# A change to a kernel

A Trainium2 kernel in raw Bass. Each change is traced through the code before it is run; then its result is given, and at the end why.

## The inputs

From the reference program:

~~~python
kernel_name = 'mk_decoder_preln_d1_seqx_r4_d2cd27'
~~~

The reference program's inputs, by name, type and shape:

~~~text
x: float32 [16, 256, 256]
ctx_2048: float32 [16, 256, 512]
mask_BxS2_fk1: float32 [16, 256]
L0_attn_w_qkv: float32 [1024, 256]
L0_attn_w_gated: float32 [512, 256]
L0_attn_w_proj: float32 [256, 512]
L0_attn_decay: float32 [8]
L0_xattn_W_src: float32 [512, 512]
L0_xattn_b_src: float32 [512]
L0_xattn_W_tgt: float32 [256, 256]
L0_xattn_b_tgt: float32 [256]
L0_xattn_W_out: float32 [256, 512]
L0_xattn_b_out: float32 [256]
L0_ffn_rw1: float32 [256, 256]
L0_ffn_rb1: float32 [256]
L0_ffn_rw2: float32 [256, 8]
L0_ffn_rb2: float32 [8]
L0_ffn_ew1: float32 [8, 256, 512]
L0_ffn_eb1: float32 [8, 512]
L0_ffn_ew2: float32 [8, 512, 256]
L0_ffn_eb2: float32 [8, 256]
~~~

## The kernel

This version passes the check below. Parts that the changes do not touch are left out, as marked.

~~~python
import concourse.bass as bass
from concourse import mybir
from contextlib import ExitStack
B, T, D, CTX = 16, 256, 256, 512
P = 128
NT = B * T // P
TPB = T // P
KD, KC = D // P, CTX // P
NH = 8
DV = 512 // NH
DH = D // NH
HPG = P // DH
KV = 512 // P
E, H = 8, 512
KH = H // P
SC = T + P
EPS = 1e-5
BANK = 512
NEG = -1e30
R_ITEMS = (["dve"] * 4 + ["act"] * 3 + ["dve"] * 5 + ["act"] + ["dve"] * 4 + ["dve"] * 3 + ["act"]
# ... lines 21 to 30 stand in the diff
TOPK = 2
CAP = B * T + P
FT = (TOPK * B * T + E * (P - 1)) // P
FT += -FT % 4
CONSTS = 17
EARLY = 4
ROWS = E * CAP + P
C_ID, C_W, C_E, ROW = D, D + 1, D + 3, D + 4
SCALE = DH ** -0.5
def previous(items, n, ring):
    m = n - ring
    if m < 0:
# ... lines 43 to 45 left out
def build(nc, x, ctxT, maskrow, maskcol, wqkT, wvT, wgT, wpT, decay, wsT, bsk, bsv, wtT, bt, woT, bo,
# ... lines 47 to 55 left out
    with ctx:
# ... lines 57 to 111 left out
        xa = s1("xa", [P, TPB, D])
        xr = s1("xr", [P, TPB, D])
# ... lines 114 to 121 left out
        ctx_raw = s1("ctx_raw", [P, KC, T])
        ctx_sb = s1("ctx_sb", [P, 2, KC, T], f32r)
# ... lines 124 to 127 left out
        v2 = s1("v2", [P, TPB, D])
# ... lines 129 to 147 left out
        mcol = s1("mcol", [P, NT])
# ... lines 149 to 153 left out
        before = s1("before", [P, P], bf16)
# ... lines 155 to 208 left out
        x_filled = sem("x_filled")
        r_by_act = sem("r_by_act")
        r_by_dve = sem("r_by_dve")
        x_by_act = sem("x_by_act")
# ... lines 213 to 215 left out
        x_by_dve = sem("x_by_dve")
# ... lines 217 to 232 left out
        ctx_hi = sem("ctx_hi")
# ... lines 234 to 239 left out
        bvo_in = sem("bvo_in")
# ... lines 241 to 253 left out
        xa_used = sem("xa_used")
# ... lines 255 to 290 left out
        ctx_in = sem("ctx_in")
# ... lines 292 to 296 left out
        xn_s = [sem(f"xn{n}") for n in range(3)]
# ... lines 298 to 300 left out
        x_all_ = {"act": X_ITEMS.count("act"), "dve": X_ITEMS.count("dve")}
        z_all = {"act": Z_ITEMS.count("act"), "dve": Z_ITEMS.count("dve")}
        r_by = {"act": r_by_act, "dve": r_by_dve}
        x_by = {"act": x_by_act, "dve": x_by_dve}
# ... lines 305 to 307 left out
        def x_read(b, n):
            return x_by[X_ITEMS[n]], (b + 1) * x_all_[X_ITEMS[n]] + X_ITEMS[:n + 1].count(X_ITEMS[n])
# ... lines 310 to 315 left out
        def x_item(b, n):
            return (b + 1) * len(X_ITEMS) + n + 1
# ... lines 318 to 320 left out
        def x_free(b, n):
            who, k = previous(X_ITEMS, n, X_BANKS)
            return x_by[who], (b + 1) * x_all_[who] + k
# ... lines 324 to 328 left out
        def hold(eng):
            eng.sem_inc(held, 1)
        def rbank(n):
            return psum[:, n % R_BANKS, :]
        def xbank(n):
            return psum[:, R_BANKS + n % X_BANKS, :]
        zbank = psum[:, R_BANKS + X_BANKS, :]
        def tiles(b):
            return bass.ds(b * TPB, TPB)
# ... lines 338 to 340 left out
        def _(sp):
            xv = x.rearrange("(n p) d -> p n d", p=P)
            outv = out.rearrange("(n p) d -> p n d", p=P)
            def load(name, dst, src):
                sp.dma_start(dst, src).then_inc(ld[name], 16)
            def load_x(b):
                sp.dma_start(xa[:], xv[:, tiles(b), :]).then_inc(xa_in, 16)
# ... lines 348 to 356 left out
            consts = [(sel64[:], sel64_in), (sel8_raw.rearrange("p (g v) -> p g v", g=KV), sel8_in), (before_f, before_in),
                      (selh_raw.rearrange("p (g v) -> p g v", g=KD), selh_in), (iota8[:], iota_in), (base[:], base_in), (mcol[:], maskcol),
# ... lines 359 to 368 left out
            def context(b):
                sp.dma_start(ctx_raw[:], ctxT[bass.ds(b, 1)].rearrange("a p f -> (a p) f")
                             .rearrange("p (c s) -> p c s", c=KC)).then_inc(ctx_in, 16)
                sp.dma_start(mrow[:], maskrow[bass.ds(b, 1)].rearrange("a s -> (a s)").partition_broadcast(P)
                             ).then_inc(mrow_in, 16)
            def store_x2(b):
                sp.wait_ge(xc_s, b + 1)
                sp.dma_start(outv[:, tiles(b), :], xc[:]).then_inc(x2_out, 16)
            context(0)
            sp.wait_ge(xa_used, 1)
            load_x(1)
            load("wp", w_p[:], wpT)
            load("wt", w_t[:], wtT)
            load("wo", w_o[:], woT)
            load("r", w_r1[:], rw1)
# ... lines 384 to 396 stand in the diff
            def weights(e):
                for n, src in enumerate((ew1, ew2)):
                    sp.dma_start(w12[:, e, n, 1, :].bitcast(f32), src[:, e, :]).then_inc(w_in[e], 16)
            sp.wait_ge(*r_read(B - 1, R_RB + 1))
            for e in range(EARLY):
                weights(e)
            sp.wait_ge(*x_read(B - 1, X_O))
            for e in range(EARLY, E):
                weights(e)
            store_x2(B - 1)
            sp.wait_ge(ld["const"], CONSTS * 16)
            sp.dma_start(out[B * T:B * T + P, :], pad[:, 0:D]).then_inc(x2_out, 16)
            sp.wait_ge(pads_s, 1)
            for e in range(E):
                at = sp.value_load(run_i[0:1, e:e + 1], min_val=e * CAP, max_val=e * CAP + B * T)
                sp.dma_start(slot_in[bass.ds(at, P), :], pad[:]).then_inc(padded, 16)
            sp.dma_start(slot_in[E * CAP:ROWS, :], pad[:]).then_inc(padded, 16)
            sp.wait_ge(tab_s, 4)
            sp.wait_ge(padded, 16 * (E + 1))
            sp.wait_ge(scattered, 16 * TOPK * NT)
            sp.wait_ge(phase1, 4)
            def load_tile(i, slot):
                at = sp.value_load(tab[0:1, 1, bass.ds(i, 1)], min_val=0, max_val=ROWS - P)
                sp.dma_start(xt[:, slot, :], slot_in[bass.ds(at, P), :]).then_inc(xt_in[slot], 16)
            for i in range(2):
                load_tile(i, i)
            for i in range(2, 4):
                sp.wait_ge(xT_f, done(i - 2))
                sp.wait_ge(picked, i - 1)
                load_tile(i, i % 2)
            with sp.Fori(2, FT // 2) as h:
                for slot in range(2):
                    i = 2 * h + slot
                    sp.wait_ge(xT_f, done(i - 2))
                    hold(sp)
                    sp.wait_ge(picked, i - 1)
                    hold(sp)
                    load_tile(i, slot)
        @block.tensor
        def _(pe):
# ... lines 437 to 451 left out
            def filled(ring, ins):
                ins.then_inc({"r": r_filled, "x": x_filled, "z": z_filled}[ring], 1)
            def r_xt(b):
                pe.wait_ge(xn_s[0], b * TPB + TPB)
                pe.wait_ge(*r_free(b, R_XT))
                filled("r", transpose_rows(rbank(R_XT), xn, KD))
            def r_qk(b):
                pe.wait_ge(*r_read(b, R_XT))
                for t in range(TPB):
                    pe.wait_ge(*r_free(b, R_QK + t))
                    last = product(rbank(R_QK + t), KD, lambda k, a: xnT[:, a, k, t * P:(t + 1) * P],
                                   lambda k, a: w_qk[:, a, k, :])
                    filled("r", last)
# ... lines 465 to 527 left out
            def x_y(b):
                pe.wait_ge(*r_read(b, R_RB + 1))
                pe.wait_ge(*x_free(b, X_Y))
                for t in range(TPB):
                    for g in range(KV):
                        last = mm(xbank(X_Y)[:, t * D:(t + 1) * D], yT[:, g, t * P:(t + 1) * P], w_p[:, g, :],
                                  g == 0, g == KV - 1)
                filled("x", last)
            def x_t2(b):
                pe.wait_ge(xn_s[1], TPB * (b + 1))
                pe.wait_ge(*x_free(b, X_T2))
                filled("x", transpose_rows(xbank(X_T2), xn2, KD))
            def x_k(b):
                pe.wait_ge(ctx_lo, b + 1)
                pe.wait_ge(*x_free(b - 1, X_NK))
                for g in range(KD):
                    last = product(xbank(X_NK)[:, g * T:(g + 1) * T], KC,
# ... lines 545 to 552 stand in the diff
            def x_q(b):
                pe.wait_ge(*x_read(b, X_T2))
                pe.wait_ge(*x_free(b, X_Q))
                for g in range(KD):
                    for k in range(KD):
                        last = mm(xbank(X_Q)[:, g * T:(g + 1) * T], w_t[:, k, g * P:(g + 1) * P], t2T[:, k, :],
                                  k == 0, k == KD - 1)
                filled("x", last)
            def x_scores(b, t, r):
                if t == 0 and r == 0:
                    pe.wait_ge(*x_read(b, X_Q))
                    pe.wait_ge(neg_done, b + 1)
                n = X_S[t][r]
                pe.wait_ge(*x_free(b, n))
                o = xbank(n)
# ... lines 568 to 573 left out
            def x_probs(b, t, r):
                n = X_P[t] + r
                pe.wait_ge(*x_read(b, X_S[t][r]))
                pe.wait_ge(*x_free(b, n))
                for s in range(TPB):
                    for g in range(KD):
                        last = nc.tensor.transpose(xbank(n)[:, (s * KD + g) * P:(s * KD + g + 1) * P],
                                                   pr[:, g * HPG + r, s * P:(s + 1) * P], ident[:])
                filled("x", last)
            def x_u(b):
                pe.wait_ge(ri_s, 2 * (b + 1))
                pe.wait_ge(*x_free(b, X_RS))
                for t in range(TPB):
                    last = nc.tensor.transpose(xbank(X_RS)[0:2 * NH, t * P:(t + 1) * P],
                                               ri_parts[:, t].rearrange("p a h -> p (a h)").bitcast(f32), ident[:])
                filled("x", last)
                pe.wait_ge(*x_read(b, X_P[1] + 2))
                pe.wait_ge(*x_read(b, X_P[1] + 3))
                pe.wait_ge(*x_free(b, X_U))
                for h in range(NH):
                    g, r = h // HPG, DH * (h % HPG)
                    for s in range(TPB):
                        last = mm(xbank(X_U)[r:r + DH, g * T:(g + 1) * T], v2[:, s, h * DH:(h + 1) * DH],
                                  pT[:, s, h, :], s == 0, s == TPB - 1)
                filled("x", last)
            def x_rb(b):
                pe.wait_ge(*x_read(b, X_RS))
                pe.wait_ge(*x_free(b, X_RB))
                for g in range(KD):
                    last = mm(xbank(X_RB)[:, g * T:(g + 1) * T], selh[:, g, :], riT[:], True, True)
                filled("x", last)
            def x_out(b):
                pe.wait_ge(*x_read(b, X_RB))
                pe.wait_ge(*x_free(b, X_O))
                for t in range(TPB):
                    o = xbank(X_O)[:, t * D:(t + 1) * D]
# ... lines 610 to 614 left out
            def z_t3(b):
                pe.wait_ge(xn_s[2], TPB * (b + 1))
# ... lines 617 to 632 left out
                        mm(o, r1[:, k, t * P:(t + 1) * P], w_r2[:, k, :], k == 0, False)
                    last = mm(o, ones1[0:1, :], b_r2[:], False, True)
                filled("z", last)
            def z_rank(b):
                pe.wait_ge(pick_s, b + 1)
                pe.wait_ge(*z_free(b, Z_RK))
                o = zbank
                mm(o[:, 0:E], before[:], pick[:, 0, :], True, True)
                mm(o[:, E:2 * E], before[:], pick[:, 1, :], True, False)
                mm(o[:, E:2 * E], onesb[:], pick[:, 0, :], False, True)
                mm(o[:, 2 * E:3 * E], onesb[:], pick[:, 0, :], True, False)
# ... lines 644 to 655 stand in the diff
                if x: x_q(j)
                if z: z_lg(k)
                if x: x_scores(j, 0, 0)
                if x: x_v(j, 1)
                if x: x_scores(j, 0, 1)
                if r: r_qkt(i)
                if x: x_scores(j, 0, 2)
                if r: r_v(i, 0, 0)
                if x: x_scores(j, 0, 3)
                if r: r_v(i, 0, 1)
                if r: r_scores(i, 0)
# ... lines 667 to 675 left out
                if x: x_probs(j, 0, 3)
                if x: x_scores(j, 1, 0)
                if x: x_scores(j, 1, 1)
                if r: r_v(i, 1, 0)
                if x: x_scores(j, 1, 2)
                if x: x_scores(j, 1, 3)
                if r: r_v(i, 1, 1)
                for h in range(4):
                    if r: r_scores(i, 4 + h)
                    if x: x_probs(j, 1, h)
                if r: r_out(i)
# ... lines 687 to 698 stand in the diff
            pe.wait_ge(const_lo, C_G)
            r_g(0, 0, 0)
            r_g(0, 0, 1)
            r_qkt(0)
            pe.wait_ge(const_lo, C_V)
            r_v(0, 0, 0)
            r_v(0, 0, 1)
            r_scores(0, 0)
            r_g(0, 1, 0)
            r_scores(0, 1)
            r_g(0, 1, 1)
            r_scores(0, 2)
            r_scores(0, 3)
            r_v(0, 1, 0)
            r_v(0, 1, 1)
            for h in range(4, NH):
                r_scores(0, h)
            r_out(0)
            pe.wait_ge(ld["const"], CONSTS * 16)
            r_var(0)
# ... lines 719 to 732 stand in the diff
            def turn_rows(i, half, slot):
                pe.wait_ge(xt_in[slot], 16 * (half + 1))
                pe.wait_ge(xT_lo, done(i - 2))
                for k in range(KD):
                    last = nc.tensor.transpose(psum[:, slot, k * P:(k + 1) * P], xt[:, slot, k * P:(k + 1) * P],
                                               ident[:])
                last.then_inc(xT_f, 1)
            def hidden(i, e, slot):
                pe.wait_ge(xT_lo, done(i))
                pe.wait_ge(sil_s, done(i - 2))
                o = psum[:, 2 + slot, :]
                for k in range(KD):
                    for n, (a, w) in enumerate(PAIRS):
                        mm(o, xT[:, slot, a, k * P:(k + 1) * P],
                           w12[:, bass.ds(e, 1), 0, w, k * H:(k + 1) * H].rearrange("p a f -> p (a f)"),
                           k == 0 and n == 0, False)
                mm(o, ones2[:], bias[:, bass.ds(e * H, H)], False, True).then_inc(l1_f, 1)
# ... lines 750 to 756 left out
            def output(i, e, slot):
# ... lines 758 to 760 left out
                for k in range(KH):
                    for n, (a, w) in enumerate(PAIRS):
                        mm(o, hT[:, slot, a, k * P:(k + 1) * P],
                           w12[:, bass.ds(e, 1), 1, w, k * D:(k + 1) * D].rearrange("p a f -> p (a f)"),
                           k == 0 and n == 0, False)
                mm(o, ones2[:], bias[:, bass.ds(e * D + E * H, D)], False, True).then_inc(l2_f, 1)
            def expert(i):
                return pe.value_load(tab[0:1, 0, bass.ds(i, 1)], min_val=0, max_val=E - 1)
# ... lines 769 to 779 left out
            pe.sem_inc(xT_f, 2)
            pe.sem_inc(l1_f, 2)
            pe.sem_inc(hT_f, 2)
            pe.sem_inc(l2_f, 2)
# ... lines 784 to 791 left out
            with pe.Fori(1, FT // 4 - 1) as turn:
                for k in range(4):
                    step(4 * turn + k, 2 * turn + k // 2, k)
# ... lines 795 to 801 left out
        def _(dve):
            V = nc.vector
            def norm_stats(b, n, rows):
                hold(dve)
# ... lines 806 to 808 left out
                hold(dve)
                for t in range(TPB):
                    V.bn_aggr(mv[:, n, t, :], stats[:, n, t, :]).then_inc(aggr[n], 1)
            def norm_rows(b, n, rows, dst):
                dve.wait_ge(rstd_s[n], b + 1)
                for t in range(TPB):
                    V.tensor_scalar(dst[:, t, :], rows[:, t, :], mv[:, n, t, 0:1], rstd[:, n, t:t + 1],
                                    ALU.subtract, ALU.mult).then_inc(xn_s[n], 1)
            def r_norm1a(b):
                dve.wait_ge(xa_in, 16 * (b + 1))
                norm_stats(b, 0, xa)
            def r_norm1b(b):
                if not isinstance(b, int) or b > 0:
                    dve.wait_ge(r_filled, r_item(b - 1, R_XT))
                norm_rows(b, 0, xa, xn)
            def r_low(b):
                dve.wait_ge(xnT_hi, b + 1)
                V.tensor_tensor(xnT[:, 1].rearrange("p c s -> p (c s)"), rbank(R_XT),
                                xnT[:, 0].rearrange("p c s -> p (c s)").bitcast(f32), ALU.subtract
                                ).then_inc(r_by_dve, 1)
            def r_rotate(b):
                for t in range(TPB):
                    dve.wait_ge(r_filled, r_item(b, R_QK + t))
                    p = rbank(R_QK + t)
                    V.tensor_tensor(rot_a[:, t, :], p, rc[:, t, :], ALU.mult).then_inc(rotab, 1)
                    pv = p.rearrange("p (h two j) -> p h two j", two=2, j=DH // 2)
                    sv = rs[:, t, :].rearrange("p (h two j) -> p h two j", two=2, j=DH // 2)
                    bv = rot_b[:, t, :].rearrange("p (h two j) -> p h two j", two=2, j=DH // 2)
                    V.tensor_tensor(bv[:, :, 0, :], pv[:, :, 1, :], sv[:, :, 0, :], ALU.mult).then_inc(rotab, 1)
                    V.tensor_tensor(bv[:, :, 1, :], pv[:, :, 0, :], sv[:, :, 1, :], ALU.mult
                                    ).then_inc(r_by_dve, 1)
# ... lines 840 to 866 left out
            def x_x1(b):
                dve.wait_ge(x_filled, x_item(b, X_Y))
                dve.wait_ge(xa_used, b + 1)
                V.tensor_tensor(xb[:].rearrange("p t d -> p (t d)"), xbank(X_Y), xr[:].rearrange("p t d -> p (t d)"),
                                ALU.add).then_inc(x_by_dve, 1)
                dve.wait_ge(*x_read(b, X_Y))
# ... lines 873 to 875 left out
            def x_k(b):
                dve.wait_ge(x_filled, x_item(b - 1, X_NK))
                dve.wait_ge(mrow_in, 16 * (b + 1))
                V.tensor_scalar(neg[:], mrow[:], 0.0, NEG, ALU.is_equal, ALU.mult).then_inc(neg_done, 1)
                for g in range(KD):
                    ins = V.scalar_tensor_tensor(k2T[:, g, :], xbank(X_NK)[:, g * T:(g + 1) * T], b_k[:, g:g + 1],
                                                 mrow[:], ALU.add, ALU.mult)
                ins.then_inc(x_by_dve, 1)
            def x_q(b):
                dve.wait_ge(x_filled, x_item(b, X_Q))
                for g in range(KD):
                    ins = V.scalar_tensor_tensor(q2T[:, g, :], xbank(X_Q)[:, g * T:(g + 1) * T], b_q[:, g:g + 1],
                                                 mrow[:], ALU.add, ALU.mult)
                ins.then_inc(x_by_dve, 1)
            def x_max(b, t, rs):
                for r in rs:
                    n = X_S[t][r]
                    dve.wait_ge(x_filled, x_item(b, n))
                    V.tensor_reduce(mx[:, t, r::HPG], xbank(n).rearrange("p (g s) -> p g s", g=KD), AX.X, ALU.max
# ... lines 895 to 898 left out
            def x_probs(b, t, r):
                n = X_P[t] + r
                dve.wait_ge(x_filled, x_item(b, n))
                V.tensor_copy(pT[:, :, r::HPG, t * P:(t + 1) * P],
                              xbank(n).rearrange("p (s g t) -> p s g t", s=TPB, g=KD)).then_inc(x_by_dve, 1)
            def x_rinv(b):
                dve.wait_ge(*x_read(b, X_S[1][3]))
# ... lines 906 to 912 left out
            def x_u(b):
                dve.wait_ge(*x_read(b, X_U))
                dve.wait_ge(x_filled, x_item(b, X_RB))
                V.tensor_tensor(uT[:].rearrange("p g t -> p (g t)"), xbank(X_RB),
                                u_raw[:].rearrange("p g t -> p (g t)"), ALU.mult).then_inc(x_by_dve, 1)
            def x_x2(b):
                dve.wait_ge(x_filled, x_item(b, X_O))
                dve.wait_ge(x2_out, 16 * b)
                flat_c = xc[:].rearrange("p t d -> p (t d)")
                V.tensor_tensor(flat_c, xbank(X_O), xb[:].rearrange("p t d -> p (t d)"), ALU.add
                                ).then_inc(x_by_dve, 1)
                dve.wait_ge(*x_read(b, X_O))
                norm_stats(b, 2, xc)
            def x_norm3(b):
                dve.wait_ge(scattered, 16 * TOPK * TPB * b)
                norm_rows(b, 2, xc, xn3[:, :, 0:D])
                dve.wait_ge(xn_s[2], TPB * (b + 1))
# ... lines 930 to 934 left out
            def z_route(b):
# ... lines 936 to 939 left out
                hold(dve)
# ... lines 941 to 943 left out
                hold(dve)
# ... lines 945 to 967 left out
            def z_slots(b):
                dve.wait_ge(z_filled, z_item(b, Z_RK))
                rank = zbank
                V.tensor_tensor(row[:], rank[:, 0:TPB * E].rearrange("p (t e) -> p t e", t=TPB),
                                run[:].unsqueeze(1).to_broadcast([P, TPB, E]), ALU.add).then_inc(row_s, 1)
                dve.wait_ge(row_s, b + 1)
                V.tensor_tensor(run[:], rank[:, TPB * E:(TPB + 1) * E], run[:], ALU.add).then_inc(z_by_dve, 1)
                V.tensor_tensor(pm[:], oh[:], row[:].unsqueeze(2).to_broadcast([P, TPB, TOPK, E]), ALU.mult
                                ).then_inc(pm_s, 1)
                dve.wait_ge(pm_s, b + 1)
                V.tensor_reduce(posf[:].rearrange("p t k -> p (t k)"), pm[:].rearrange("p t k e -> p (t k) e"), AX.X,
                                ALU.add).then_inc(row2_s, 1)
                dve.wait_ge(row2_s, b + 1)
                dve.wait_ge(scattered, 16 * TOPK * TPB * b)
# ... lines 982 to 994 stand in the diff
                if z: z_route(k)
                if x: x_max(j, 0, (1, 2, 3))
                if r: r_decay(i, (0, 1))
                if z: z_pick(k)
                if x: x_probs(j, 0, 1)
                if r: r_gate(i, 1)
                if r: r_decay(i, (2, 3))
                if x: x_probs(j, 0, 3)
                if x: x_max(j, 1, (0, 1))
                if z: z_slots(k)
                if x: x_max(j, 1, (2, 3))
                if r: r_decay(i, (4, 5))
                if x: x_probs(j, 1, 1)
                if r: r_decay(i, (6, 7))
                if x: x_rinv(j)
                if x: x_probs(j, 1, 3)
# ... lines 1011 to 1019 stand in the diff
                for n in range(2):
# ... lines 1021 to 1027 stand in the diff
            dve.wait_ge(ones_s, 1)
            V.tensor_copy(ones2[:], ones1[0:2, :])
            V.memset(ones1b[:], 1.0)
            V.memset(onesb[:], 1.0).then_inc(setup, 1)
            def low_const(n, w, raw):
                dve.wait_ge(const_hi, n)
                flat_w = w.rearrange("p a k f -> p a (k f)")
                V.tensor_tensor(flat_w[:, 1], raw, flat_w[:, 0].bitcast(f32), ALU.subtract
                                ).then_inc(const_lo, 1)
            r_norm1a(0)
            r_norm1b(0)
            low_const(C_QK, w_qk[:], qk_raw)
            r_low(0)
# ... lines 1041 to 1053 left out
            r_rotate(0)
# ... lines 1055 to 1068 left out
            V.tensor_scalar(w_r2[:], w_r2[:], 0.5, None, ALU.mult).then_inc(setup2, 1)
            dve.wait_ge(setup2, 2)
            r_decay(0, (0, 1))
            r_gate(0, 1)
            r_decay(0, range(2, NH))
            V.tensor_copy(sel8[:].rearrange("p g v -> p (g v)"), sel8_raw).then_inc(sel_s, 1)
            V.tensor_copy(selh[:].rearrange("p g v -> p (g v)"), selh_raw).then_inc(sel_s, 1)
            r_z(0)
            r_var(0)
            low_const(C_S, w_s[:], s_raw)
            V.tensor_copy(b_vo_parts[:, 0, :], b_vo_raw[:]).then_inc(bvo_s, 1)
            dve.wait_ge(bvo_s, 1)
# ... lines 1081 to 1095 stand in the diff
            z_r1(B - 1)
            for e in range(4, 6):
                low_weights(e)
            z_route(B - 1)
            z_pick(B - 1)
            z_slots(B - 1)
            dve.drain().then_inc(phase1, 1)
            steps = [0]
            def after(ins):
                steps[0] += 1
                ins.then_inc(n_s, 1)
                dve.wait_ge(n_s, steps[0])
            for count in (xT_lo, hT_lo):
                dve.sem_inc(count, 2)
            dve.wait_ge(*z_read(B - 1, Z_RK))
# ... lines 1111 to 1148 left out
            def pick_weight(i, half, slot):
                dve.wait_ge(xt_in[slot], 16 * (half + 1))
                e = tab_f[:, bass.ds(i, 1)]
# ... lines 1152 to 1154 left out
                V.tensor_copy(id_tile[:, bass.ds(i, 1)], xt[:, slot, C_ID:C_ID + 1])
                dve.wait_ge(wpart_s, 2 * (i + 1))
                V.tensor_tensor(w_tile[:, bass.ds(i, 1)], w_part[:, slot, 0:1], w_part[:, slot, 1:2], ALU.add
                                ).then_inc(picked, 1)
            def number(i, place):
                dve.wait_ge(freed, i + 1)
                V.tensor_copy(yi[:, place:place + 1], id_tile[:, bass.ds(i, 1)]).then_inc(yi_s, 1)
# ... lines 1162 to 1177 left out
            with dve.Fori(1, FT // 4 - 1) as turn:
                for k in range(4):
                    step(4 * turn + k, 2 * turn + k // 2, k)
# ... lines 1181 to 1187 left out
        def _(act):
            A = nc.scalar
            def copy(dst, src, ring, name=None):
                A.activation(dst, src, ACT.Copy).then_inc({"r": r_by_act, "x": x_by_act, "z": z_by_act}[ring], 1)
            def flat(a):
                return a.rearrange("p c s -> p (c s)")
            def r_xt(b):
                act.wait_ge(r_filled, r_item(b, R_XT))
                A.activation(flat(xnT[:, 0]), rbank(R_XT), ACT.Copy).then_inc(xnT_hi, 1)
# ... lines 1197 to 1199 left out
            def r_g(b, n):
                act.wait_ge(r_filled, r_item(b, R_G[n]))
                A.activation(flat(gate[:, 2 * n:2 * n + 2, :]), rbank(R_G[n]), ACT.Tanh, scale=0.5).then_inc(th_g, 1)
            def r_qkt(b):
                act.wait_ge(r_filled, r_item(b, R_QT))
                copy(flat(qT[:]), rbank(R_QT), "r")
                act.wait_ge(r_filled, r_item(b, R_KT))
                copy(flat(kT[:]), rbank(R_KT), "r")
            def r_sq(b):
                for n in range(2):
                    act.wait_ge(r_filled, r_item(b, R_O + n))
                    A.activation(flat(sq[:, 2 * n:2 * n + 2, :]), rbank(R_O + n), ACT.Square
                                 ).then_inc(sq_done, 1)
            def r_gt(b):
                act.wait_ge(r_filled, r_item(b, R_GT))
                copy(gr[:], rbank(R_GT)[0:2 * NH, 0:T], "r")
# ... lines 1216 to 1224 stand in the diff
                act.wait_ge(nmx_s, HPG * (TPB * b + t) + r + 1)
                if t:
                    act.wait_ge(x_filled, x_item(b, X_P[0] + r))
                for g in range(KD):
                    h = g * HPG + r
                    ins = A.activation(pr[:, h, :], xbank(n)[:, g * T:(g + 1) * T], ACT.Exp,
                                       bias=nmx[:, t, h:h + 1], scale=SCALE, accum_out=rsum[:, t, h:h + 1])
                ins.then_inc(x_by_act, 1)
            def x_probs(b, t, r):
                n = X_P[t] + r
                act.wait_ge(x_filled, x_item(b, n))
                for s in range(TPB):
                    ins = A.activation(pT[:, s, r::HPG, t * P:(t + 1) * P],
                                       xbank(n)[:, s * 2 * P:(s + 1) * 2 * P].rearrange("p (g t) -> p g t", g=KD),
                                       ACT.Copy)
                ins.then_inc(x_by_act, 1)
            def x_u(b):
                act.wait_ge(x_filled, x_item(b, X_RS))
                copy(riT[:], xbank(X_RS)[0:2 * NH, 0:T], "x")
                act.wait_ge(x_filled, x_item(b, X_U))
                copy(flat(u_raw[:]), xbank(X_U), "x")
            def z_t3(b):
                act.wait_ge(z_filled, z_item(b, Z_T3))
                copy(flat(t3T[:]), zbank, "z")
            def z_r1(b):
                act.wait_ge(z_filled, z_item(b, Z_R1))
                for g in range(KD):
                    A.activation(r1th[:, g, :], zbank[:, g * T:(g + 1) * T], ACT.Tanh, bias=b_r1h[:, g:g + 1],
                                 scale=0.5)
                    ins = A.activation(r1[:, g, :], zbank[:, g * T:(g + 1) * T], ACT.Identity,
                                       bias=b_r1[:, g:g + 1])
                ins.then_inc(z_by_act, 1)
            def z_route(b):
                act.wait_ge(dlt_s, b + 1)
# ... lines 1259 to 1269 stand in the diff
                if r: r_qkt(i)
                if x: x_exp(j, 0, 1)
                if x: x_exp(j, 0, 2)
                if r: r_v(i, 0)
                if x: x_exp(j, 0, 3)
                if z: z_route(k)
# ... lines 1276 to 1281 stand in the diff
                if r: r_v(i, 1)
                if x: x_exp(j, 1, 3)
                if x: x_probs(j, 1, 0)
                if x: x_probs(j, 1, 2)
# ... lines 1286 to 1297 stand in the diff
                flat_w = w.rearrange("p a k f -> p a (k f)")
                A.activation(flat_w[:, 0], raw, ACT.Copy).then_inc(const_hi, 1)
            high_const(w_qk[:], qk_raw, ld["wqk"], 16)
            r_xt(0)
            high_const(w_g[:], g_raw, ld["wg"], 16)
            high_const(w_vc[:], vc_raw, wvc_done, KD)
            r_g(0, 0)
            r_qkt(0)
            r_v(0, 0)
# ... lines 1307 to 1319 stand in the diff
            z_t3(B - 1)
            high_weights(4)
            z_r1(B - 1)
            high_weights(5)
            z_route(B - 1)
            for e in range(6, E):
                high_weights(e)
            act.drain().then_inc(phase1, 1)
            act.sem_inc(xT_hi, 2)
            act.sem_inc(sil_s, 2)
            act.sem_inc(hT_hi, 2)
            act.sem_inc(y_s, 2)
            act.wait_ge(phase1, 4)
            def high_rows(i, slot):
                act.wait_ge(xT_f, done(i))
                act.wait_ge(l1_f, done(i - 2))
                A.activation(xT[:, slot, 0, :], psum[:, slot, 0:KD * P], ACT.Copy).then_inc(xT_hi, 1)
            def silu(i, slot):
                act.wait_ge(l1_f, done(i))
                act.wait_ge(hT_f, done(i - 2))
                A.activation(hid[:, slot, :], psum[:, 2 + slot, :], ACT.Silu).then_inc(sil_s, 1)
            def high_hidden(i, slot):
                act.wait_ge(hT_f, done(i))
                act.wait_ge(l2_f, done(i - 2))
                A.activation(hT[:, slot, 0, :], psum[:, 4 + slot, :], ACT.Copy).then_inc(hT_hi, 1)
            def weigh(i, place):
# ... lines 1346 to 1348 left out
                A.activation(yo[:, place, :], psum[:, 6 + place % 2, 0:D], ACT.Copy, scale=w_tile[:, bass.ds(i, 1)]
# ... lines 1350 to 1364 left out
            with act.Fori(1, FT // 4 - 1) as turn:
                for k in range(4):
                    step(4 * turn + k, 2 * turn + k // 2, k)
# ... lines 1368 to 1374 left out
        def _(pool):
            G = nc.gpsimd
            def root(b, n):
                pool.wait_ge(aggr[n], TPB * (b + 1))
                hold(pool)
                G.tensor_scalar(veps[:, n, :], mv[:, n, :, 1], EPS, None, ALU.add).then_inc(veps_s[n], 1)
                pool.wait_ge(veps_s[n], b + 1)
                G.tensor_tensor(rstd[:, n, :], veps[:, n, :], mhalf[:, 0:TPB], ALU.pow).then_inc(rstd_s[n], 1)
            def rotate(b):
                for t in range(TPB):
                    pool.wait_ge(*r_read(b, R_QK + t))
                    G.tensor_tensor(rot_a[:, t, :], rot_a[:, t, :], rot_b[:, t, :], ALU.add).then_inc(rot, 1)
            def groups(b):
                pool.wait_ge(*r_read(b, R_VAR))
                G.tensor_tensor(grt[:].rearrange("p t h -> p (t h)"), gvt[:].rearrange("p t h -> p (t h)"),
                                mhalf[:], ALU.pow).then_inc(grt_s, 1)
                pool.wait_ge(grt_s, b + 1)
                hold(pool)
                G.tensor_copy(gr_parts[:, :, 0, :], grt[:]).then_inc(gr_s, 1)
# ... lines 1394 to 1411 stand in the diff
                                ).then_inc(ctx_lo, 1)
            def scatter(b):
                pool.wait_ge(pos_s, b + 1)
                hold(pool)
                for t in range(TPB):
                    for k in range(TOPK):
# ... lines 1418 to 1431 stand in the diff
            for part in range(2):
                for n in range(2):
# ... lines 1434 to 1441 stand in the diff
            def add_tile(i, half, k):
                slot = k % 2
                if not isinstance(i, int) or i > 1:
                    others = pool.value_load(tab[0:1, 2, bass.ds(i, 1)], min_val=16, max_val=16 * FT)
                    pool.wait_ge(added[slot], 16 * half)
                    pool.sem_inc(freed, 1)
                pool.wait_ge(y_s, done(i))
                hold(pool)
                pool.wait_ge(yi_s, i + 1)
                hold(pool)
                if not isinstance(i, int) or i > 1:
                    pool.wait_ge(added[1 - slot], others)
                    hold(pool)
                elif i == 1:
                    pool.wait_ge(added[0], 16)
                G.indirect_dma_start(out[:, :], bass.IndirectOffsetOnAxis(ap=yi[:, k:k + 1], axis=0),
# ... lines 1458 to 1463 left out
            pool.sem_inc(freed, 4)
            pool.wait_ge(x2_out, 16 * (B + 1))
            for k in range(4):
                add_tile(k, k // 2, k)
            with pool.Fori(1, FT // 4) as turn:
                for k in range(4):
                    add_tile(4 * turn + k, 2 * turn + k // 2, k)
# ... lines 1471 to 1473 left out
def shape_constants():
# ... lines 1475 to 1478 left out
    scale = vec[None, :] ** (pos[:, None] / f(512.0))
# ... lines 1480 to 1484 left out
    for s in (scale, f(1.0) / scale):
# ... lines 1486 to 1498 left out
    return {"rot_c": rot_c, "rot_s": rot_s, "delta": delta, "ident_in": np.eye(P, dtype=f),
# ... lines 1500 to 1502 left out
            "pad_in": np.where(np.arange(ROW)[None, :] == C_ID, B * T + np.arange(P)[:, None], 0).astype(f),
            "parity_in": np.tile(np.arange(FT) % 2, (P, 1)).astype(f),
            "ids_in": np.arange(B * T, dtype=f).reshape(NT, P).T,
            "base_in": np.tile(np.arange(E, dtype=f) * f(CAP), (P, 1))}
def kernel(**inputs):
# ... lines 1508 to 1519 left out
    arrays = {
        "x": a["x"].reshape(B * T, D),
        "ctxT": a["ctx_2048"].reshape(B, T, KC, P).transpose(0, 3, 2, 1).reshape(B, P, KC * T),
# ... lines 1523 to 1541 left out
    args["out"] = nc.dram_tensor("out", (B * T + P, D), mb.dt.float32, kind="ExternalOutput").ap()
    build(nc, **args)
    r = run(nc, [feed], core_ids=[0])
    return r.results[0]["out"][0:B * T].reshape(B, T, D)
~~~

## The check

Each version is built for the chip and then run in the instruction-level simulator with its race detector on. The run must end, and the outputs must be finite and agree with the reference within bounds. A version can fail by a data race, a semaphore race, a deadlock, NaN or inf, wrong values, a read of memory that it has not written, or a refusal by the build. The simulator fills memory that was never written with NaN and refuses most reads of bytes that still belong to an earlier tile.

## Change 1, to the kernel above

~~~diff
--- before.py
+++ after.py
@@ -21,10 +21,10 @@
            + ["dve"] * 2)
 (R_XT, R_QK, R_G, R_QT, R_KT, R_V, R_S, R_O, R_VAR, R_GT, R_RB) = (
     0, 1, (3, 9), 4, 5, (6, 12), (7, 8, 10, 11, 13, 14, 15, 16), 17, 19, 20, 21)
-X_ITEMS = (["act", "dve", "act", "dve"] + ["act"] * 5 + ["act", "dve"] * 2 + ["act"] * 4 + ["act", "dve"] * 2
-           + ["act", "act", "dve", "dve", "dve"])
-(X_V, X_Y, X_T2, X_Q, X_S, X_P, X_RS, X_U, X_RB, X_O, X_NK) = (
-    (0, 5), 1, 2, 3, ((4, 6, 7, 8), (13, 14, 15, 16)), (9, 17), 21, 22, 23, 24, 25)
+X_ITEMS = (["dve", "act", "dve"] + ["act"] * 5 + ["act", "dve"] * 2 + ["act"] * 4 + ["act", "dve"] * 2
+           + ["act", "act", "dve", "dve", "dve", "act"])
+(X_Y, X_T2, X_Q, X_S, X_V1, X_P, X_RS, X_U, X_RB, X_NK, X_O, X_NV) = (
+    0, 1, 2, ((3, 5, 6, 7), (12, 13, 14, 15)), 4, (8, 16), 20, 21, 22, 23, 24, 25)
 Z_ITEMS = ["act", "act", "dve", "dve"]
 Z_T3, Z_R1, Z_LG, Z_RK = 0, 1, 2, 3
 R_BANKS, X_BANKS, Z_BANKS = 3, 4, 1
@@ -384,13 +384,13 @@
             load("ffn", b_raw[:, 0:E * H // P], eb1)
             load("ffn", b_raw[:, E * H // P:], eb2)
             with sp.Fori(1, B - 1) as b:
-                sp.wait_ge(x_filled, x_item(b - 1, X_V[1]))
+                sp.wait_ge(x_filled, x_item(b - 1, X_V1))
                 sp.wait_ge(*x_read(b - 1, X_Q))
                 context(b)
                 sp.wait_ge(xa_used, b + 1)
                 load_x(b + 1)
                 store_x2(b - 1)
-            sp.wait_ge(x_filled, x_item(B - 2, X_V[1]))
+            sp.wait_ge(x_filled, x_item(B - 2, X_V1))
             sp.wait_ge(*x_read(B - 2, X_Q))
             context(B - 1)
             store_x2(B - 2)
@@ -545,8 +545,8 @@
                                    lambda k, a: w_s[:, a, k, g * P:(g + 1) * P], lambda k, a: ctx_sb[:, a, k, :])
                 filled("x", last)
             def x_v(b, t):
-                pe.wait_ge(*x_free(b, X_V[t]))
-                o = xbank(X_V[t])[:, 0:D]
+                pe.wait_ge(*(x_free(b, X_V1) if t else x_free(b - 1, X_NV)))
+                o = xbank(X_V1 if t else X_NV)[:, 0:D]
                 product(o, KC, lambda k, a: ctx_sb[:, a, k, t * P:(t + 1) * P], lambda k, a: w_s[:, a, k, D:2 * D],
                         ends=False)
                 filled("x", mm(o, ones2[:], b_vo[:, 0:D], False, True))
@@ -644,12 +644,11 @@
                 filled("z", mm(o[:, 2 * E:3 * E], onesb[:], pick[:, 1, :], False, True))
             def turn(i, r, x, z):
                 j, k = i - 1, i - 2
-                if x: x_v(j, 0)
+                if r: r_xt(i)
                 if x: x_y(j)
                 if z: z_t3(k)
-                if r: r_xt(i)
+                if r: r_qk(i)
                 if z: z_r1(k)
-                if r: r_qk(i)
                 if x: x_t2(j)
                 if r: r_g(i, 0, 0)
                 if r: r_g(i, 0, 1)
@@ -687,12 +686,13 @@
                 if x: x_u(j)
                 if r: r_var(i)
                 if x: x_rb(j)
+                if r: x_k(i)
                 if x: x_out(j)
                 if r: r_gt(i)
-                if r: x_k(i)
+                if r: x_v(i, 0)
                 if r: r_rb(i)
             pe.wait_ge(ld["ident"], 16)
-            pe.sem_inc(x_filled, len(X_ITEMS) - 1)
+            pe.sem_inc(x_filled, X_NK)
             r_xt(0)
             pe.wait_ge(const_lo, C_QK)
             r_qk(0)
@@ -719,14 +719,17 @@
             r_gt(0)
             pe.wait_ge(const_lo, C_S)
             x_k(0)
+            pe.drain().then_inc(x_filled, 1)
+            pe.wait_ge(bvo_in, 4 * 16)
+            x_v(0, 0)
             pe.wait_ge(sel_s, 2)
             r_rb(0)
             for n, k in (("wp", 1), ("wt", 1), ("wo", 1), ("r", 1)):
                 pe.wait_ge(ld[n], 16 * k)
-            pe.wait_ge(bvo_in, 4 * 16)
             turn(1, True, True, False)
-            with pe.Fori(2, B) as i:
+            with pe.Fori(2, B - 1) as i:
                 turn(i, True, True, True)
+            turn(B - 1, True, True, True)
             turn(B, False, True, True)
             turn(B + 1, False, False, True)
             pe.drain().then_inc(phase1, 1)
@@ -982,13 +985,12 @@
                 V.tensor_copy(posu[:], posf[:]).then_inc(pos_s, 1)
             def turn(i, r, x, z):
                 j, k = i - 1, i - 2
-                if r: r_norm1a(i)
-                if r: r_norm1b(i)
+                more = not isinstance(i, int) or i < B - 1
+                if r: r_low(i)
                 if x: x_x1(j)
-                if r: r_low(i)
                 if x: x_norm2(j)
+                if r: r_rotate(i)
                 if z: z_r1(k)
-                if r: r_rotate(i)
                 if x: x_q(j)
                 if r: r_gate(i, 0)
                 if x: x_max(j, 0, (0,))
@@ -1011,9 +1013,11 @@
                 if r: r_z(i)
                 if r: r_var(i)
                 if x: x_u(j)
+                if r: x_k(i)
                 if x: x_x2(j)
-                if r: x_k(i)
+                if more: r_norm1a(i + 1)
                 if r: r_y(i)
+                if more: r_norm1b(i + 1)
                 if x: x_norm3(j)
             def low_weights(e):
                 dve.wait_ge(hi_w, 2 * (e + 1))
@@ -1021,7 +1025,7 @@
                     V.tensor_tensor(w12[:, e, n, 1, :], w12[:, e, n, 1, :].bitcast(f32),
                                     w12[:, e, n, 0, :].bitcast(f32), ALU.subtract).then_inc(lo_w, 1)
             dve.sem_inc(r_by_dve, r_all["dve"])
-            dve.sem_inc(x_by_dve, x_all_["dve"] - 1)
+            dve.sem_inc(x_by_dve, x_all_["dve"] - 2)
             dve.sem_inc(z_by_dve, z_all["dve"])
             V.memset(mhalf[:], -0.5)
             V.memset(ones1[:], 1.0).then_inc(ones_s, 1)
@@ -1081,15 +1085,19 @@
             V.tensor_tensor(b_vo_parts[:, 1, :], b_vo_raw[:], b_vo_parts[:, 0, :].bitcast(f32), ALU.subtract
                             ).then_inc(bvo_s, 1)
             x_k(0)
+            dve.drain().then_inc(x_by_dve, 1)
+            r_norm1a(1)
             r_y(0)
+            r_norm1b(1)
             dve.wait_ge(ld["ffn"], 2 * 16)
             V.tensor_copy(b_parts[:, 0, :], b_raw[:]).then_inc(b_parts_s, 1)
             dve.wait_ge(b_parts_s, 1)
             V.tensor_tensor(b_parts[:, 1, :], b_raw[:], b_parts[:, 0, :].bitcast(f32), ALU.subtract
                             ).then_inc(b_parts_s, 1)
             turn(1, True, True, False)
-            with dve.Fori(2, B) as i:
+            with dve.Fori(2, B - 1) as i:
                 turn(i, True, True, True)
+            turn(B - 1, True, True, True)
             turn(B, False, True, True)
             for e in range(4):
                 low_weights(e)
@@ -1216,9 +1224,17 @@
             def x_t2(b):
                 act.wait_ge(x_filled, x_item(b, X_T2))
                 copy(flat(t2T[:]), xbank(X_T2), "x")
+            def keep_x(b):
+                act.wait_ge(xn_s[0], TPB * (b + 1))
+                if not isinstance(b, int) or b > 0:
+                    act.wait_ge(*x_read(b - 1, X_Y))
+                A.activation(flat(xr[:]), flat(xa[:]), ACT.Copy).then_inc(xa_used, 1)
+            def high_context(b):
+                act.wait_ge(ctx_in, 16 * (b + 1))
+                A.activation(flat(ctx_sb[:, 0]), flat(ctx_raw[:]), ACT.Copy).then_inc(ctx_hi, 1)
             def x_v(b, t):
-                act.wait_ge(x_filled, x_item(b, X_V[t]))
-                A.activation(v2[:, t, :], xbank(X_V[t])[:, 0:D], ACT.Copy, scale=mcol[:, bass.ds(b * TPB + t, 1)]
+                act.wait_ge(x_filled, x_item(b, X_V1) if t else x_item(b - 1, X_NV))
+                A.activation(v2[:, t, :], xbank(X_V1 if t else X_NV)[:, 0:D], ACT.Copy, scale=mcol[:, bass.ds(b * TPB + t, 1)]
                              ).then_inc(x_by_act, 1)
             def x_exp(b, t, r):
                 n = X_S[t][r]
@@ -1259,11 +1275,11 @@
                 A.activation(e2[:], dlt[:], ACT.Exp).then_inc(e2_s, 1)
             def turn(i, r, x, z):
                 j, k = i - 1, i - 2
-                if x: x_v(j, 0)
+                if r: r_xt(i)
                 if z: z_t3(k)
-                if r: r_xt(i)
                 if z: z_r1(k)
                 if x: x_t2(j)
+                if r: keep_x(i)
                 if r: r_g(i, 0)
                 if x: x_exp(j, 0, 0)
                 if x: x_v(j, 1)
@@ -1276,6 +1292,7 @@
                 if x: x_probs(j, 0, 0)
                 if r: r_g(i, 1)
                 if x: x_probs(j, 0, 2)
+                if r: high_context(i)
                 if x: x_exp(j, 1, 0)
                 if x: x_exp(j, 1, 1)
                 if x: x_exp(j, 1, 2)
@@ -1286,12 +1303,13 @@
                 if r: r_sq(i)
                 if x: x_u(j)
                 if r: r_gt(i)
+                if r: x_v(i, 0)
             def high_weights(e):
                 act.wait_ge(w_in[e], 2 * 16)
                 for n in range(2):
                     A.activation(w12[:, e, n, 0, :], w12[:, e, n, 1, :].bitcast(f32), ACT.Copy).then_inc(hi_w, 1)
             act.sem_inc(r_by_act, r_all["act"])
-            act.sem_inc(x_by_act, x_all_["act"])
+            act.sem_inc(x_by_act, x_all_["act"] - 1)
             act.sem_inc(z_by_act, z_all["act"])
             def high_const(w, raw, sem_, count):
                 act.wait_ge(sem_, count)
@@ -1307,13 +1325,17 @@
             r_g(0, 1)
             high_const(w_s[:], s_raw, ld["ws"], 16)
             r_v(0, 1)
+            keep_x(0)
+            high_context(0)
             r_sq(0)
             r_gt(0)
             act.wait_ge(ld["const"], CONSTS * 16)
+            x_v(0, 0)
             act.wait_ge(setup2, 2)
             turn(1, True, True, False)
-            with act.Fori(2, B) as i:
+            with act.Fori(2, B - 1) as i:
                 turn(i, True, True, True)
+            turn(B - 1, True, True, True)
             turn(B, False, True, True)
             for e in range(4):
                 high_weights(e)
@@ -1394,18 +1416,9 @@
                 pool.wait_ge(gr_s, 2 * b + 1)
                 G.tensor_tensor(gr_parts[:, :, 1, :], grt[:], gr_parts[:, :, 0, :].bitcast(f32), ALU.subtract
                                 ).then_inc(gr_s, 1)
-            def keep_x(b):
-                pool.wait_ge(xn_s[0], TPB * (b + 1))
-                if not isinstance(b, int) or b > 0:
-                    pool.wait_ge(*x_read(b - 1, X_Y))
+            def low_context(b):
+                pool.wait_ge(ctx_hi, b + 1)
                 hold(pool)
-                G.tensor_copy(xr[:], xa[:]).then_inc(xa_used, 1)
-            def split_context(b):
-                pool.wait_ge(ctx_in, 16 * (b + 1))
-                hold(pool)
-                G.tensor_copy(ctx_sb[:, 0].rearrange("p c s -> p (c s)"),
-                              ctx_raw[:].rearrange("p c s -> p (c s)")).then_inc(ctx_hi, 1)
-                pool.wait_ge(ctx_hi, b + 1)
                 G.tensor_tensor(ctx_sb[:, 1].rearrange("p c s -> p (c s)"),
                                 ctx_raw[:].rearrange("p c s -> p (c s)"),
                                 ctx_sb[:, 0].rearrange("p c s -> p (c s)").bitcast(f32), ALU.subtract
@@ -1418,14 +1431,14 @@
                         G.indirect_dma_start(slot_in[:, :], bass.IndirectOffsetOnAxis(ap=posu[:, t, k:k + 1], axis=0),
                                              xn3[:, t, :], None).then_inc(scattered, 16)
             def turn(i, r, x, z):
-                if r: root(i, 0)
+                if isinstance(i, int) and i == 0: root(0, 0)
                 if x: root(i - 1, 1)
-                if r: keep_x(i)
                 if r: rotate(i)
+                if r: low_context(i)
                 if z: scatter(i - 2)
-                if r: split_context(i)
                 if r: groups(i)
                 if x: root(i - 1, 2)
+                if not isinstance(i, int) or i < B - 1: root(i + 1, 0)
             pool.wait_ge(setup, 1)
             turn(0, True, False, False)
             pool.wait_ge(bvo_s, 2)
@@ -1434,8 +1447,9 @@
                     pool.dma_start(b_vo[part:part + 1, n * D:(n + 1) * D],
                                    b_vo_parts[:, part, n * D // P:(n + 1) * D // P]).then_inc(bvo_in, 16)
             turn(1, True, True, False)
-            with pool.Fori(2, B) as i:
+            with pool.Fori(2, B - 1) as i:
                 turn(i, True, True, True)
+            turn(B - 1, True, True, True)
             turn(B, False, True, True)
             turn(B + 1, False, False, True)
             pool.drain().then_inc(phase1, 1)
~~~

### Trace

1. Hunks in order.
- X ring renumbered: Y 0, T2 1, Q 2, S 3/5/6/7 and 12-15, V1 4, P 8-11 and 16-19, RS 20, U 21, RB 22, NK 23, O 24, NV 25. It stays at 26 items over 4 banks.
- SP loop waits: `X_V[1]` becomes `X_V1`.
- PE `x_v`: t=0 uses NV of round b-1.
- PE `turn`: `r_xt` and `r_qk` move earlier, `x_k(i)` goes before `x_out(j)`, `x_v(i,0)` goes after `r_gt`. The preset of `x_filled` becomes `X_NK`.
- PE prologue: drain increment of `x_filled`, `x_v(0,0)`, earlier `bvo_in` wait. Loop to B-1, then turn(B-1) unrolled.
- DVE `turn`: `r_norm1a/b(i+1)` move to the end under `more`, `x_k(i)` goes before `x_x2(j)`. Preset -2, drain increment, `r_norm1a(1)`, `r_norm1b(1)`.
- ACT: gains `keep_x`, `high_context`, late `x_v(i,0)`; preset -1.
- Pool: loses `keep_x`, keeps `low_context`; `root(i+1,0)` moves to the end of the turn.

2. Ring owners. DVE items are 0, 2, 9, 11, 17, 19, 22, 23, 24, so nine. ACT items are 1, 3-8, 10, 12-16, 18, 20, 21, 25, so seventeen. PE issue order in a full turn is Y, T2, Q, S00, V1, the other scores, P, S1/P1, RS, U, RB, then `x_k(i)` 23, `x_out(j)` 24, `x_v(i,0)` 25. This is item order, and the DVE order `x_u, x_k, x_x2` and ACT order `x_u, x_v(i,0)` agree.

3. Prologue counts. `pe.sem_inc(x_filled, X_NK)` gives 23. `x_k(0)` gives 24, which equals `x_item(-1, 23)`. The drain gives 25 for the absent O, and `x_v(0,0)` gives 26, which equals `x_item(-1, 25)`. DVE preset is 9-2=7, `x_k(0)` makes 8, the drain 9. ACT preset is 16, and `x_v(0,0)` makes 17. `x_free(-1, X_NV)` looks back to item 21, ACT count 16, already met. The drains wait for the engine to be idle, so these increments follow the earlier ones. The prologue stands.

4. Does the prologue hang on Pool? Pool turn(0) ends in `root(1,0)`, needing `aggr[0]` at 4 from DVE `r_norm1a(1)`. That needs `load_x(1)`, behind `xa_used >= 1`, which ACT `keep_x(0)` gives before `r_sq(0)`. Pool then sends `b_vo`; PE waits `bvo_in` at 64 before `x_v(0,0)` and `r_rb(0)`. DVE's `r_y(0)`, which uses `r_rb`, stands after `r_norm1a(1)`. No cycle.

5. `xa`/`xr`. `keep_x(i)` waits `xn_s[0] >= 2(i+1)`, so the norm has finished reading `xa`, and `x_read(i-1, X_Y)`, so `x_x1(i-1)` has read `xr`. SP then loads `xa` behind `xa_used >= i+1`. For i=1 these are 4, DVE count 10, and `xa_used` 2. Ordered on both sides.

6. `ctx_raw`/`ctx_sb`. SP's `context(b)` waits for V1 of b-1. PE took `ctx_lo` before `x_k(b-1)`, so Pool's reads of `ctx_raw` and ACT's before them are done. ACT's `high_context(b)` waits `ctx_in`, which follows V1, PE's last read of `ctx_sb` for b-1. `low_context` waits `ctx_hi`. The two ACT copies are SBUF to SBUF with shapes [P, KC*T] and [P, TPB*D] on both sides. Both are legal operands.

7. `v2[:,0]` is now written for batch i at the end of turn i. Can it overwrite what `x_u(j)` reads? ACT waits `x_item(j, X_NV)`, and PE fills NV after `x_u(j)`. The order closes there. `k2T` and `neg` for batch i are written after `x_item(j, X_NK)`, which PE fills after all scores of j.

8. `xn` for i+1: `r_norm1b(i+1)` waits `r_item(i, R_XT)`, which PE fills after its read. Pool `root(i+1,0)` needs `aggr[0]` from `r_norm1a(i+1)`, whose `xa_in` comes from SP iteration b=i, issued before that iteration's `store_x2`. At i=B-2=14 `load_x(15)` is the last load; at i=15 `more` is false in DVE and the Pool condition is false as well. The left-out lines of `norm_stats` cannot be checked.

9. Middle turn i=2: rounds are indexed by j=1. At entry `x_filled` is 26 + 26 = 52; Y makes 53, equal to `x_item(1,0)` = 2*26+1. RB makes 75, `x_k(2)` 76, `x_out(1)` 77 = 52+25, `x_v(2,0)` 78. Consistent.

10. Last x turn: `turn(B, False, True, True)` with B=16, j=15. After the prologue 26 and fifteen full turns (i=1..15), `x_filled` is 26 + 15*26 = 416. Here r is false, so `if r: x_k(i)` and `if r: x_v(i, 0)` are skipped. Items 0..22 bring it to 416 + 23 = 439. `x_out(15)` adds its one fill: 440.

11. What does DVE demand? `x_x2(15)` begins `dve.wait_ge(x_filled, x_item(b, X_O))`, and `x_item(15, 24)` = 16*26 + 24 + 1 = 441. Nothing supplies the missing one: the drain that stands in for a skipped item exists only in the prologue. PE has no later x item, since `turn(B+1, False, False, True)` runs only the z part. In the old numbering NK was item 25, after O at 24, so skipping it left O's count intact. Now NK is 23 and its hole lies below O.

12. Could a left-out line fill the hole? The omitted tail of `x_out` is unchanged and is used in every turn; an extra increment there would break the count of step 9. The unprinted part of PE's `turn` (667 to 675) is unchanged too and lies among scores and probs. The lines after the loop are in the hunk and show no increment. The other side is short as well: DVE would have 9 + 15*9 + 7 + 1 = 152 after O, while `x_read(15, X_O)` asks 16*9 + 9 = 153, and SP waits on the same value before the last expert weights.

13. Consequence: DVE stops at `x_x2(15)` and never reaches `phase1`. `phase1` needs 4, so ACT stays there, and SP waits on `x_read(B - 1, X_O)`. The run cannot end.

14. Weighing: the ownership moves of `xr`, `ctx_sb`, `v2` and `xn` are each closed by a printed wait, and no race or unwritten read shows before the last x turn. The short count, 440 against 441, is certain on every schedule. The expected outcome is a hang in the x part of turn 16.

Verdict before the run: it deadlocks (chance of passing: 3 in 100).

### Result

The version deadlocked.

~~~text
DeadlockException: Deadlock detected!
simulate(): machine quiescent with 17 timeline(s) still parked — deadlock:
  core 0 I-153: parked on SemWait { wait: SyncWait { sync_type: semaphore, id: 122, ant_name: Some("x_by_dve"), wait_mode: sem_ge_imm, wait_value: Some(153), wait_reg: None }, receive_overhead_ns: 0 }
  core 0 I-2005: parked on SemWait { wait: SyncWait { sync_type: semaphore, id: 214, ant_name: Some("xn2"), wait_mode: sem_ge_imm, wait_value: Some(32), wait_reg: None }, receive_overhead_ns: 12 }
  core 0 I-4668: parked on SemWait { wait: SyncWait { sync_type: semaphore, id: 115, ant_name: Some("x_filled"), wait_mode: sem_ge_imm, wait_value: Some(441), wait_reg: None }, receive_overhead_ns: 11 }
  core 0 I-5504: parked on SemWait { wait: SyncWait { sync_type: semaphore, id: 119, ant_name: Some("z_filled"), wait_mode: sem_ge_imm, wait_value: Some(61), wait_reg: None }, receive_overhead_ns: 8 }
[cut]
~~~

## Trying a fix

Steps 10 to 12 found it: I-4668 waits for `x_filled` 441 against 440, and I-153 for `x_by_dve` 153 against 152. Item `X_NK`, skipped in `turn(B, False, True, True)`, needs a stand-in increment from both `pe` and `dve`. The message is cut.

~~~diff
--- before.py
+++ after.py
@@ -688,4 +688,5 @@
                 if x: x_rb(j)
                 if r: x_k(i)
+                elif x: pe.drain().then_inc(x_filled, 1)
                 if x: x_out(j)
                 if r: r_gt(i)
@@ -1015,4 +1016,5 @@
                 if x: x_u(j)
                 if r: x_k(i)
+                elif x: dve.drain().then_inc(x_by_dve, 1)
                 if x: x_x2(j)
                 if more: r_norm1a(i + 1)
~~~

Only turn 16 has `x` without `r`, so each drain runs once. `x_filled` then reaches 440 before `x_out(15)` and 441 with it; `x_by_dve` reaches 152 before `x_x2(15)` and 153 with it. Both drains follow the increments that earlier waits count. `X_NV` is also skipped, but nothing printed waits for it in that round. The remaining risk is a fault in the expert phase, which the hang kept from running; its code is unchanged. Chance of passing: 88 in 100.

The patched version passed the check.

The run confirms that the two counts were all that stopped the program, and that the moves of the change and the expert phase pass the check; the patched version was not run on a chip. It cures the fault and keeps the whole change. The drains add next to no waiting: `x_out(15)` already waits for the read of `X_RB`, and `x_x2(15)` for the fill of `X_O`; the order that they do add puts each stand-in increment behind its engine's earlier ones. The two lines were tested only together. The text before the patch sets 153 against 152 for `x_by_dve`; by the code's count it stood at 151 at the hang, because `x_x2(15)` was parked before its add, and 152 is the count that the add would have made.

## Why change 1 failed

The deciding rule comes from the code: a wait on an absolute count is met only once that many increments have come, so an item skipped below the awaited one leaves the count short unless another increment makes it up. Before the change `X_NK` was 25, after `X_O` at 24, so the last x turn skipped an item above everything that it still waited for. A chip would hang too, since no instruction supplies the missing count; not run there.

The trace in hindsight. The forecast was right, by the right cause. Steps 10 to 12 decided it, and their counts hold on recount.

Step 13 is false in "`phase1` needs 4, so ACT stays there". ACT runs `z_t3(B - 1)` before that wait, and its fill comes from PE's `z_t3(15)`, which is parked on `xn2` at 32. ACT therefore stops earlier, likely at the parked wait on `z_filled` for 61.

Step 12 partly rests on left-out lines 667 to 675 and the tail of `x_out`; the hang shows that no hidden increment fills the gap. The patched version passes with the moves of steps 5 to 8 unchanged. Step 8 leaves part of `norm_stats` unseen.

To carry over. When ring items counted by absolute semaphore values are renumbered, check each peeled or final turn that skips an item: a skipped item now numbered below one that is still awaited needs a stand-in increment, or a lower awaited count, in each semaphore that counts both items: the fill semaphore, and the read semaphore where one engine owns both.
